# Hand-synchronised gated cross-attention and ternary FFN kernel: semaphore bookkeeping in the mask-compaction prologue, the weight statistics and the constant fills

A Trainium2 kernel in raw Bass, reviewed for correctness before it was run.

## The reference

~~~python
import numpy as np
import jax
import jax.numpy as jnp
def _softmax(x, axis=-1):
    return jax.nn.softmax(x, axis=axis)
def _gelu(x):
    return jax.nn.gelu(x, approximate=True)
def _silu(x):
    return jax.nn.silu(x)
def _sigmoid(x):
    return jax.nn.sigmoid(x)
def _layernorm(x, axis=-1, eps=1e-05):
    m = jnp.mean(x, axis=axis, keepdims=True)
    v = jnp.var(x, axis=axis, keepdims=True)
    return (x - m) / jnp.sqrt(v + eps)
def _scatter_add(tgt, idx, src, axis=0):
    return tgt.at[idx].add(src)
def _segment_sum(src, seg, n):
    return jax.ops.segment_sum(src, seg, n)
kernel_name = 'mk_flamingo_gated_d1_seqx_r4_e0b8fb'
def setup_inputs(seed: int=0):
    np.random.seed(seed)
    _w = jnp.asarray
    def _rec_inputs():
        import jax
        import jax.numpy as jnp
        _rk = jax.random.key(seed)
        x = -0.000125 + 0.9999 * jax.random.normal(jax.random.fold_in(_rk, 1), (8, 512, 512), jnp.float32)
        _lenS = 512 - jax.random.randint(jax.random.fold_in(_rk, 7), (8,), 0, max(1, 512 // 4) + 1, jnp.int32)
        _lenS2 = 1601 - jax.random.randint(jax.random.fold_in(_rk, 8), (8,), 0, max(1, 1601 // 4) + 1, jnp.int32)
        _ctx_2048P = jax.random.normal(jax.random.fold_in(_rk, 11), (8, 16, 512), jnp.float32)
        _ctx_2048c = jax.random.dirichlet(jax.random.fold_in(_rk, 511), 0.3 * jnp.ones((16,), jnp.float32), (8, 1601))
        _ctx_2048t = jnp.einsum('bsk,bkd->bsd', _ctx_2048c, _ctx_2048P)
        _ctx_2048t = _ctx_2048t * jax.lax.rsqrt(jnp.mean(jnp.square(_ctx_2048t)) + 1e-12) * 0.953939
        ctx_2048 = -0.000514642 + 1.00011 * (_ctx_2048t + 0.3 * jax.random.normal(jax.random.fold_in(_rk, 611), (8, 1601, 512), jnp.float32))
        _validS = jnp.arange(512)[None, :] < _lenS[:, None]
        _validS2 = jnp.arange(1601)[None, :] < _lenS2[:, None]
        _causal = jnp.tril(jnp.ones((512, 512), dtype=bool))
        mask_BxS2_bk0 = jnp.logical_not(jnp.broadcast_to(_validS2[:, :], (8, 1601)))
        _g = jax.random.normal(jax.random.fold_in(_rk, 9001), (2, 1), jnp.float32)
        _g = jnp.sign(_g) * jnp.maximum(jnp.abs(_g), 1.0) + (_g == 0) * 1.0
        g_xattn = _g[0]
        g_ffn = _g[1]
        return (x, ctx_2048, mask_BxS2_bk0, g_xattn, g_ffn)
    x, ctx_2048, mask_BxS2_bk0, g_xattn, g_ffn = _rec_inputs()
    def _L0_xattn_setup():
        import jax, jax.numpy as jnp
        import numpy as np
        key = jax.random.key(seed)
        k1, k2, k3 = jax.random.split(key, 3)
        B, S, D, M = (8, 512, 512, 128)
        hidden_states = jax.random.normal(k1, (B, S, D), dtype=jnp.float32)
        memory_tokens = jax.random.normal(k2, (B, M, D), dtype=jnp.float32)
        memory_mask = jax.random.randint(k3, (B, M), 0, 2).astype(jnp.bool_)
        return {'hidden_states': hidden_states, 'memory_tokens': memory_tokens, 'memory_mask': memory_mask}
    _L0_xattn_all = _L0_xattn_setup()
    _L0_xattn_in = {k: v for k, v in _L0_xattn_all.items() if k in ()}
    del _L0_xattn_all
    def _L0_ffn_setup():
        import jax, jax.numpy as jnp
        import numpy as np
        EPS = 1e-05
        def _quant_weight(w):
            scale = jnp.mean(jnp.abs(w)) + EPS
            wq = jnp.clip(jnp.round(w / scale), -1.0, 1.0)
            return (wq, scale)
        def _quant_act(x):
            s = jnp.max(jnp.abs(x), axis=-1, keepdims=True) / 127.0 + EPS
            xq = jnp.clip(jnp.round(x / s), -128.0, 127.0)
            return (xq, s)
        def _qlinear(x, w):
            wq, ws = _quant_weight(w)
            xq, xs = _quant_act(x)
            y = jnp.einsum('bsi,oi->bso', xq, wq)
            return y * xs * ws
        key = jax.random.key(seed)
        k1, k2, k3, k4 = jax.random.split(key, 4)
        H, I = (512, 2048)
        x = jax.random.normal(k1, (4, 1024, H), dtype=jnp.float32)
        w_gate = jax.random.normal(k2, (I, H), dtype=jnp.float32) * (1.0 / np.sqrt(H))
        w_up = jax.random.normal(k3, (I, H), dtype=jnp.float32) * (1.0 / np.sqrt(H))
        w_down = jax.random.normal(k4, (H, I), dtype=jnp.float32) * (1.0 / np.sqrt(I))
        return {'x': x, 'w_gate': w_gate, 'w_up': w_up, 'w_down': w_down}
    _L0_ffn_all = _L0_ffn_setup()
    _L0_ffn_in = {k: v for k, v in _L0_ffn_all.items() if k in ('w_gate', 'w_up', 'w_down')}
    del _L0_ffn_all
    return {'x': x, 'ctx_2048': ctx_2048, 'mask_BxS2_bk0': mask_BxS2_bk0, 'g_xattn': g_xattn, 'g_ffn': g_ffn, 'L0_ffn_w_gate': _L0_ffn_in['w_gate'], 'L0_ffn_w_up': _L0_ffn_in['w_up'], 'L0_ffn_w_down': _L0_ffn_in['w_down']}
def reference(x, ctx_2048, mask_BxS2_bk0, g_xattn, g_ffn, L0_ffn_w_gate, L0_ffn_w_up, L0_ffn_w_down):
    import jax
    import jax.numpy as jnp
    def _L0_xattn_ref(hidden_states, memory_tokens, memory_mask):
        import jax, jax.numpy as jnp
        import numpy as np
        B, S, D = hidden_states.shape
        scale = 1.0 / jnp.sqrt(jnp.asarray(D, hidden_states.dtype))
        scores = jnp.einsum('bsd,bmd->bsm', hidden_states, memory_tokens) * scale
        neg_inf = jnp.asarray(-1e+30, scores.dtype)
        scores = jnp.where(memory_mask[:, None, :], scores, neg_inf)
        attn = jax.nn.softmax(scores, axis=-1)
        readout = jnp.einsum('bsm,bmd->bsd', attn, memory_tokens)
        valid_b = jnp.any(memory_mask, axis=-1)
        out = jnp.where(valid_b[:, None, None], readout, jnp.zeros_like(readout))
        return out
    def _L0_ffn_ref(x, w_gate, w_up, w_down):
        import jax, jax.numpy as jnp
        import numpy as np
        EPS = 1e-05
        def _quant_weight(w):
            scale = jnp.mean(jnp.abs(w)) + EPS
            wq = jnp.clip(jnp.round(w / scale), -1.0, 1.0)
            return (wq, scale)
        def _quant_act(x):
            s = jnp.max(jnp.abs(x), axis=-1, keepdims=True) / 127.0 + EPS
            xq = jnp.clip(jnp.round(x / s), -128.0, 127.0)
            return (xq, s)
        def _qlinear(x, w):
            wq, ws = _quant_weight(w)
            xq, xs = _quant_act(x)
            y = jnp.einsum('bsi,oi->bso', xq, wq)
            return y * xs * ws
        gate = jax.nn.silu(_qlinear(x, w_gate))
        up = _qlinear(x, w_up)
        return _qlinear(gate * up, w_down)
    x = x + jnp.tanh(g_xattn[0]) * _L0_xattn_ref(_layernorm(x, axis=-1), ctx_2048, mask_BxS2_bk0)
    x = x + jnp.tanh(g_ffn[0]) * _L0_ffn_ref(_layernorm(x, axis=-1), L0_ffn_w_gate, L0_ffn_w_up, L0_ffn_w_down)
    return x
_drawn_inputs = setup_inputs
def setup_inputs(seed=0):
    import zlib
    import numpy as np
    out = dict(_drawn_inputs(seed))
    spreads = {}
    factors = {}
    for name, (base, spread) in spreads.items():
        noise = np.random.default_rng([zlib.crc32(name.encode()), seed]).standard_normal(out[name].shape)
        drawn = base * np.exp(spread * noise) if base else spread * noise
        out[name] = jnp.asarray(drawn.astype(out[name].dtype))
    for name, factor in factors.items():
        out[name] = (out[name] * factor).astype(out[name].dtype)
    return out
~~~

## The kernel before

This version failed with a data race:

~~~text
RaceCondition: Single-core race (core 0)
READ(S) without proper synchronization with prior op WRITE(S) which is DVE instruction #10, but this READ is only synchronized with DVE instructions through #9.
Prior Instruction I-11643 : DVE TensorTensor wait:S[c_v]>=9 out=[dt.float32@S_set:[[6656, 128], [1, 169]]] in=[dt.float32@pf_set:[[208, 128], [0, 13], [1, 13]], dt.float32@slotc_set:[[13, 128], [1, 13], [0, 13]]] op=AluOpType.is_equal 
Current Instruction I-11652 : DVE TensorTensor wait:S[c_v]>=9 out=[dt.float32@S_set+1536:[[6656, 128], [1, 169]]] in=[dt.float32@S_set:[[6656, 128], [1, 169]], dt.float32@mT_set:[[104, 128], [0, 13], [1, 13]]] op=AluOpType.mult  update:S[c_v]++1
~~~

~~~python
from contextlib import ExitStack
import concourse.bass as bass
from concourse import mybir
F32 = mybir.dt.float32
F32R = mybir.dt.float32r
BF16 = mybir.dt.bfloat16
I32 = mybir.dt.int32
U8 = mybir.dt.uint8
ALU = mybir.AluOpType
ACT = mybir.ActivationFunctionType
AX = mybir.AxisListType
NB = 8
NT = 4
T = NB * NT
D = 512
DC = D // 128
M = 1601
NS = 13
HEAD = M - 12 * 128
I = 2048
EPS = 1e-5
SCALE = float(D) ** -0.5
NEG = 1e30
MAGIC = 12582912.0
GUESS = 1597463007.0
class Sem:
    def __init__(self, h):
        self.h, self.n = h, 0
class Queues:
    def __init__(self, names):
        self.q = {n: [] for n in names}
        self.open = {n: [] for n in names}
        self.live = {}
    def op(self, eng, fn, waits=(), inc=None, by=1):
        def run(e):
            for s, v in waits:
                if v > 0:
                    e.wait_ge(s.h, v)
            ins = fn(e)
            if inc is not None:
                ins.then_inc(inc.h, by)
        self.q[eng].append(run)
        if inc is not None:
            inc.n += by
    def plain(self, eng, fn):
        self.q[eng].append(fn)
    def begin(self, eng, j):
        def run(e):
            cm = e.If(self.live[eng] > j)
            cm.__enter__()
            self.open[eng].append(cm)
        self.q[eng].append(run)
    def other(self, eng, body):
        def close(e):
            self.open[eng].pop().__exit__(None, None, None)
            cm = e.Else()
            cm.__enter__()
            self.open[eng].append(cm)
        def end(e):
            self.open[eng].pop().__exit__(None, None, None)
        self.q[eng].append(close)
        body()
        self.q[eng].append(end)
def flamingo(nc, x, ctxt, mask, gx, gf, wg_d, wu_d, wd_d, ident_d, lower_d, slots_d, rows_d, out):
    ctx_rows = ctxt.rearrange("b m d -> (b m) d")
    x_t = x.rearrange("b (t p) d -> b p t d", p=128)
    out_t = out.rearrange("b (t p) d -> (b t) p d", p=128)
    with ExitStack() as ctx:
        def sb(name, shape, dt):
            return ctx.enter_context(nc.sbuf_tensor(name, shape, dt))
        def sem(name):
            return Sem(ctx.enter_context(nc.semaphore(name)))
        xr = sb("xr", [128, T, D], F32)
        wg = sb("wg", [128, 16, DC, 128], BF16)
        wu = sb("wu", [128, 16, DC, 128], BF16)
        wd = sb("wd", [128, 16, D], BF16)
        S = sb("S", [128, NS, 512], F32)
        kr1 = sb("kr1", [128, 2, D], F32)
        kr2 = sb("kr2", [128, 2, D], F32)
        wqn = sb("wqn", [128, 2048], BF16)
        junk = sb("junk", [128, 2048], BF16)
        dg = sb("dg", [128, NT, 128], F32)
        xn = sb("xn", [128, 2, D], F32)
        ident = sb("ident", [128, 128], F32)
        ones = sb("ones", [128, 128], F32)
        onesr = sb("onesr", [128, 2], F32R)
        mk = sb("mk", [104, 128], U8)
        fl = sb("fl", [104, 1], F32)
        slotc = sb("slotc", [128, NS], F32)
        mT = sb("mT", [128, NB, NS], F32)
        pf = sb("pf", [128, 2, NB, NS], F32)
        bias = sb("bias", [128, NB * NS], F32)
        rI = sb("rI", [1, NB * NS], I32)
        nI = sb("nI", [1, NB], I32)
        vld = sb("vld", [128, NB], F32)
        g2 = sb("g2", [1, 2], F32)
        tg = sb("tg", [128, 2], F32)
        mx = sb("mx", [128, NB, NT, NS], F32)
        bmx = sb("bmx", [128, NT], F32)
        bst = sb("bst", [128, NT, 6], F32)
        mv = sb("mv", [128, 2, NT, 2], F32)
        nw = sb("nw", [128, 4, NT], F32)
        rst = sb("rst", [128, 2, NT], F32)
        fo = sb("fo", [128, 2, NT], F32)
        wacc = sb("wacc", [128, 12], F32)
        wsum = sb("wsum", [128, 3], F32)
        wtot = sb("wtot", [128, 3], F32)
        ws = sb("ws", [128, 3], F32)
        thr = sb("thr", [128, 3, 2], F32)
        cw = sb("cw", [128, 3], F32)
        am = sb("am", [128, T], F32)
        xs = sb("xs", [128, T], F32)
        xi = sb("xi", [128, T], F32)
        sg_ = sb("sg_", [128, T, 2], F32)
        hm = sb("hm", [128, T], F32)
        hs = sb("hs", [128, T], F32)
        hi = sb("hi", [128, T], F32)
        hf = sb("hf", [128, T], F32)
        magic = sb("magic", [128, 2], F32)
        P = ctx.enter_context(nc.psum_tensor("P", [128, 8, 512], F32))
        with ExitStack() as part:
            def sb(name, shape, dt):
                return part.enter_context(nc.sbuf_tensor(name, shape, dt))
            xT = sb("xT", [128, 2, DC, 512], F32R)
            xTh, xTl = xT[:, 0], xT[:, 1]
            kTh = sb("kTh", [128, 2, DC, 128], F32R)
            kTl = sb("kTl", [128, 2, DC, 128], F32R)
            knh = sb("knh", [128, 2, D], F32R)
            knl = sb("knl", [128, 2, D], F32R)
            ph = sb("ph", [128, 2, 512], F32R)
            pl = sb("pl", [128, 2, 512], F32R)
        with ExitStack() as part:
            hq = sb("hq", [128, 2, 2048], BF16)
            hqT = sb("hqT", [128, 2, 16, 128], BF16)
        Sf = S[:, :, :].rearrange("p a b -> p (a b)")
        E = Sf[:, 0:NB * NS * NS].rearrange("p (b j c) -> p b j c", b=NB, j=NS)
        EM = Sf[:, 1536:1536 + NB * NS * NS].rearrange("p (b j c) -> p b j c", b=NB, j=NS)
        ER = Sf[0:1, 3072:3072 + NB * NS * NS].rearrange("p (b j c) -> p b j c", b=NB, j=NS)
        fb = Sf[0:104, 4608:4736]
        mkf = Sf[0:104, 4736:4864]
        lower = Sf[0:104, 4864:5072]
        rowc = Sf[0:1, 5072:5176]
        rS = Sf[0:1, 5176:5280]
        mS = Sf[:, 5280:5384]
        h = Sf[:, 0:4096].rearrange("p (r n) -> p r n", r=2)
        sg = Sf[:, 4096:6144].rearrange("p (r n) -> p r n", r=4)
        xq = wqn[:, 0:1024].rearrange("p (r n) -> p r n", r=2)
        xqT = junk[:, 0:1536].rearrange("p (r c n) -> p r c n", r=3, c=DC)
        O = [0, 1, 2, 3]
        KT, ST, TB, SUM = 4, [5, 7], 6, 7
        c_in, c_mk0, c_mk, c_g = sem("c_in"), sem("c_mk0"), sem("c_mk"), sem("c_g")
        c_one = sem("c_one")
        c_v, c_pe = sem("c_v"), sem("c_pe")
        c_tab, c_tg = sem("c_tab"), sem("c_tg")
        s_x = [sem(f"s_x{b}") for b in range(NB)]
        s_wl = [sem(f"s_wl{c}") for c in range(4)]
        s_ab, s_ws, s_wa, s_wq, s_wt, s_vw = (sem(n) for n in ("s_ab", "s_ws", "s_wa", "s_wq", "s_wt", "s_vw"))
        s_st_, s_pn, s_rs = sem("s_st_"), sem("s_pn"), sem("s_rs")
        s_xn = sem("s_xn")
        s_kt, s_h, s_l = sem("s_kt"), sem("s_h"), sem("s_l")
        s_k1 = [sem(f"s_k1_{j}") for j in range(NS)]
        s_k2 = [sem(f"s_k2_{j}") for j in range(NS)]
        s_qk, s_ss, s_tt, s_mx = (sem(n) for n in ("s_qk", "s_ss", "s_tt", "s_mx"))
        s_bx, s_dg, s_bm = sem("s_bx"), sem("s_dg"), sem("s_bm")
        s_kc, s_kn, s_sub, s_ex, s_pc, s_p, s_pv = (
            sem(n) for n in ("s_kc", "s_kn", "s_sub", "s_ex", "s_pc", "s_p", "s_pv"))
        s_fi, s_fin = sem("s_fi"), sem("s_fin")
        b_v, b_xn, b_xi, b_xr, b_xq = (sem(n) for n in ("b_v", "b_xn", "b_xi", "b_xr", "b_xq"))
        b_xt = [sem(f"b_xt{i}") for i in range(3)]
        b_g, b_u, b_sg, b_hh, b_hm, b_hr, b_hq = (
            sem(n) for n in ("b_g", "b_u", "b_sg", "b_hh", "b_hm", "b_hr", "b_hq"))
        b_ht = [sem(f"b_ht{i}") for i in range(2)]
        b_d, b_y = sem("b_d"), sem("b_y")
        s_out = sem("s_out")
        Q = Queues(["sp", "act", "dve", "pe", "pool"])
        op = Q.op
        op("sp", lambda e: e.dma_start(ident[:, :], ident_d), inc=c_in, by=16)
        op("sp", lambda e: e.dma_start(lower[:, :], lower_d), inc=c_in, by=16)
        op("sp", lambda e: e.dma_start(slotc[:, :], slots_d), inc=c_in, by=16)
        op("sp", lambda e: e.dma_start(rowc[:, :], rows_d), inc=c_in, by=16)
        op("sp", lambda e: e.dma_start(xr[:, 0:NT, :], x_t[0]), inc=s_x[0], by=16)
        def stage(c):
            return xr[:, 16 + 4 * c:20 + 4 * c, :]
        def stage_rows(c):
            return stage(c).rearrange("p t d -> p (t d)")
        def load_chunk(k):
            m, c = divmod(k, 4)
            if m < 2:
                w = (wg_d, wu_d)[m][512 * c:512 * c + 512, :].rearrange("(t p) d -> p t d", p=128)
                dst = stage(c)
            else:
                w, dst = wd_d[128 * c:128 * c + 128, :], stage_rows(c)
            op("sp", lambda e: e.dma_start(dst, w), waits=[(s_wq, k - 3)], inc=s_wl[c], by=16)
        for k in range(4):
            load_chunk(k)
        op("pool", lambda e: e.memset(mk[:, :], 0), inc=c_mk0)
        op("pool", lambda e: e.memset(ones[:, :], 1.0), inc=c_one)
        op("pool", lambda e: e.memset(mx[:, :, :, :], -3e38), inc=c_one)
        op("pool", lambda e: e.memset(magic[:, 0:1], MAGIC), inc=c_one)
        op("pool", lambda e: e.memset(magic[:, 1:2], -MAGIC), inc=c_one)
        for b in range(NB):
            op("act", lambda e, b=b: e.dma_start(
                mk[12 * b:12 * b + 12, :], mask[b, HEAD:M].rearrange("(c m) -> c m", m=128)),
               waits=[(c_mk0, 1)] if b == 0 else [], inc=c_mk, by=16)
        op("act", lambda e: e.dma_start(mk[96:104, 0:HEAD], mask[:, 0:HEAD]), inc=c_mk, by=16)
        op("act", lambda e: e.dma_start(g2[:, 0:1], gx.rearrange("(a n) -> a n", a=1)), inc=c_g, by=16)
        op("act", lambda e: e.dma_start(g2[:, 1:2], gf.rearrange("(a n) -> a n", a=1)), inc=c_g, by=16)
        def dv(fn, waits=()):
            op("dve", fn, waits=list(waits) + [(c_v, c_v.n)], inc=c_v)
        dv(lambda e: e.tensor_copy(mkf[:, :], mk[:, :]), [(c_mk, 144)])
        dv(lambda e: e.tensor_reduce(fl[:, :], mkf[:, :], AX.X, ALU.max))
        dv(lambda e: e.tensor_scalar(fb, ones[0:104, :], fl[:, 0:1], None, ALU.mult), [(c_one, 1)])
        op("pe", lambda e: e.transpose(P[:, TB, 0:104], mkf[:, :], ident[0:104, 0:104]),
           waits=[(c_v, 3), (c_in, 64)], inc=c_pe)
        op("pe", lambda e: e.matmul(P[:, 5, 0:208], fb, lower[:, :], start=True, stop=True), inc=c_pe)
        op("pe", lambda e: e.matmul(P[:, 7, 0:2], ones[0:1, :], g2[:, :], start=True, stop=True),
           waits=[(c_g, 32)], inc=c_pe)
        op("act", lambda e: e.activation(tg[:, :], P[:, 7, 0:2], ACT.Tanh), waits=[(c_pe, 3)], inc=c_tg)
        op("act", lambda e: e.activation(onesr[:, :], ones[:, 0:2], ACT.Copy), waits=[(c_one, 1)], inc=c_tg)
        dv(lambda e: e.tensor_copy(mT[:, :, 0:12], P[:, TB, 0:96].rearrange("p (b c) -> p b c", b=NB)), [(c_pe, 1)])
        dv(lambda e: e.tensor_copy(mT[:, :, 12], P[:, TB, 96:104]))
        dv(lambda e: e.tensor_copy(pf[:, :, :, :], P[:, 5, 0:208].rearrange("p (a b c) -> p a b c", a=2, b=NB)),
           [(c_pe, 2)])
        dv(lambda e: e.tensor_scalar(vld[:, :], pf[:, 0, :, 12], 1.0, tg[:, 0:1], ALU.min, ALU.mult), [(c_tg, 1)])
        dv(lambda e: e.tensor_copy(nI[:, :], pf[0:1, 0, :, 12]))
        dv(lambda e: e.tensor_tensor(pf[:, 0], pf[:, 0], pf[:, 1], ALU.mult))
        for b in range(NB):
            op("dve", lambda e, b=b: e.tensor_tensor(
                E[:, b], pf[:, 0, b, :].unsqueeze(1).broadcast_to([128, NS, NS]),
                slotc[:, :].unsqueeze(2).broadcast_to([128, NS, NS]), ALU.is_equal),
               waits=[(c_v, c_v.n)] if b == 0 else [])
        for b in range(NB):
            dv(lambda e, b=b: e.tensor_tensor(
                EM[:, b], E[:, b], mT[:, b, :].unsqueeze(1).broadcast_to([128, NS, NS]), ALU.mult))
        for b in range(NB):
            dv(lambda e, b=b: e.tensor_tensor(
                ER[:, b], E[0:1, b],
                rowc[:, NS * b:NS * b + NS].unsqueeze(1).broadcast_to([1, NS, NS]), ALU.mult))
        dv(lambda e: e.tensor_reduce(mS[:, :], EM.rearrange("p b j c -> p (b j) c"), AX.X, ALU.add))
        dv(lambda e: e.tensor_reduce(rS[:, :], ER.rearrange("p b j c -> p (b j) c"), AX.X, ALU.add))
        dv(lambda e: e.tensor_scalar(bias[:, :], mS[:, :], 1.0, NEG, ALU.subtract, ALU.mult))
        op("dve", lambda e: e.tensor_copy(rI[:, :], rS[:, :]), waits=[(c_v, c_v.n)], inc=c_tab)
        def load_live(eng, b):
            def run(e):
                e.wait_ge(c_tab.h, 1)
                Q.live[eng] = e.value_load(nI[0:1, b:b + 1], min_val=0, max_val=NS)
            Q.plain(eng, run)
        def fill(eng, sems, count):
            def run(e):
                e.drain().then_inc(sems[0].h, count)
                for s in sems[1:]:
                    e.sem_inc(s.h, count)
            Q.plain(eng, run)
        norms = [0]
        def stats(b, ready):
            r = norms[0] % 2
            norms[0] += 1
            free = norms[0] - 2
            for t in range(NT):
                op("dve", lambda e, t=t: e.bn_stats(bst[:, t, :], xr[:, NT * b + t, :]),
                   waits=ready if t == 0 else [], inc=s_st_)
            for t in range(NT):
                op("dve", lambda e, t=t: e.bn_aggr(mv[:, r, t, :], bst[:, t, :]),
                   waits=[(s_st_, s_st_.n)] if t == 0 else [], inc=s_st_ if t < NT - 1 else s_st_)
            done = s_st_.n
            def pn(fn, first=False, inc=None):
                op("pool", fn, waits=[(s_st_, done), (s_rs, free)] if first else [(s_pn, s_pn.n)],
                   inc=inc or s_pn)
            v, y, a = nw[:, 0, :], nw[:, 1, :], nw[:, 2, :]
            pn(lambda e: e.tensor_scalar(v, mv[:, r, :, 1], EPS, None, ALU.add), first=True)
            pn(lambda e: e.tensor_scalar(y.bitcast(I32), v.bitcast(I32), -0.5, GUESS, ALU.mult, ALU.add))
            for it in range(3):
                pn(lambda e: e.tensor_tensor(a, y, y, ALU.mult))
                pn(lambda e: e.tensor_tensor(a, a, v, ALU.mult))
                pn(lambda e: e.tensor_scalar(a, a, -0.5, 1.5, ALU.mult, ALU.add))
                if it < 2:
                    pn(lambda e: e.tensor_tensor(y, y, a, ALU.mult))
                else:
                    pn(lambda e: e.tensor_tensor(rst[:, r, :], y, a, ALU.mult), inc=s_rs)
            return r, s_rs.n
        def weight_abs(m):
            for c in range(4):
                op("act", lambda e, c=c: e.activation(junk[:, :], stage_rows(c), ACT.Abs,
                                                      accum_out=wacc[:, 4 * m + c:4 * m + c + 1]),
                   waits=[(s_wl[c], 16 * (m + 1))], inc=s_ab)
        def weight_scale(m):
            op("dve", lambda e: e.tensor_reduce(wsum[:, m:m + 1], wacc[:, 4 * m:4 * m + 4], AX.X, ALU.add),
               waits=[(s_ab, 4 * m + 4)], inc=s_ws)
            op("pool", lambda e: e.partition_all_reduce(wtot[:, m:m + 1], wsum[:, m:m + 1], 128,
                                                        bass.bass_isa.ReduceOp.add),
               waits=[(s_ws, m + 1)], inc=s_wa)
        def weight_thresholds(m):
            op("dve", lambda e: e.tensor_scalar(ws[:, m:m + 1], wtot[:, m:m + 1], 2.0 ** -20, EPS, ALU.mult, ALU.add),
               waits=[(s_wa, m + 1)], inc=s_vw)
            op("dve", lambda e: e.tensor_scalar(thr[:, m, 0:1], ws[:, m:m + 1], 0.5, None, ALU.mult),
               waits=[(s_vw, s_vw.n)])
            op("dve", lambda e: e.tensor_scalar(thr[:, m, 1:2], ws[:, m:m + 1], -0.5, None, ALU.mult))
            if m < 2:
                op("dve", lambda e: e.tensor_scalar(cw[:, m:m + 1], ws[:, m:m + 1], -1.0, None, ALU.mult), inc=s_vw)
            else:
                op("dve", lambda e: e.tensor_scalar(cw[:, m:m + 1], ws[:, m:m + 1], tg[:, 1:2], -1.0, ALU.mult, ALU.mult),
                   inc=s_vw)
        def weight_quant(k):
            m, c = divmod(k, 4)
            op("dve", lambda e: e.tensor_scalar(wqn[:, :], stage_rows(c), thr[:, m, 0:1], None, ALU.is_gt),
               waits=[(s_vw, s_vw.n), (s_wt, 16 * k)], inc=s_vw)
            op("dve", lambda e: e.scalar_tensor_tensor(wqn[:, :], stage_rows(c), thr[:, m, 1:2], wqn[:, :],
                                                       ALU.is_lt, ALU.subtract),
               waits=[(s_vw, s_vw.n)], inc=s_wq)
            if m < 2:
                dst = (wg, wu)[m][:, 4 * c:4 * c + 4].rearrange("p t c i -> p (t c) i")
            else:
                dst = wd[:, :, 128 * c:128 * c + 128]
            op("sp", lambda e: e.dma_start_transpose(dst, wqn[:, :]), waits=[(s_wq, k + 1)], inc=s_wt, by=16)
            if k + 4 < 12:
                load_chunk(k + 4)
        def split_transposed(src, waits_pe, dst_h, dst_l, waits_act):
            def tr(e):
                for c in range(DC):
                    ins = e.transpose(P[:, KT, 128 * c:128 * c + 128], src[:, 128 * c:128 * c + 128], ident[:, :])
                return ins
            ps = P[:, KT, :].rearrange("p (c n) -> p c n", c=DC)
            op("pe", tr, waits=waits_pe + [(s_l, s_l.n)], inc=s_kt)
            op("act", lambda e: e.activation(dst_h, ps, ACT.Copy), waits=[(s_kt, s_kt.n)] + waits_act, inc=s_h)
            op("dve", lambda e: e.tensor_tensor(dst_l, ps, dst_h.bitcast(F32), ALU.subtract),
               waits=[(s_h, s_h.n)], inc=s_l)
        def queries(b, r, ready):
            for t in range(NT):
                i = NT * b + t
                op("dve", lambda e, t=t, i=i: e.tensor_scalar(
                    xn[:, i % 2, :], xr[:, i, :], mv[:, r, t, 0:1], rst[:, r, t:t + 1], ALU.subtract, ALU.mult),
                   waits=[(s_rs, ready), (s_kt, xn_read.get(i - 2, 0))], inc=s_xn)
                split_transposed(xn[:, i % 2, :], [(s_xn, s_xn.n)],
                                 xTh[:, :, 128 * t:128 * t + 128], xTl[:, :, 128 * t:128 * t + 128],
                                 [(s_qk, NS * b)])
                xn_read[i] = s_kt.n
        xn_read = {}
        def fill_loads(sems, b, j):
            def run(e):
                for s in sems[j:]:
                    if b:
                        e.wait_ge(s.h, 16 * b)
                    e.sem_inc(s.h, 16)
            Q.plain("sp", run)
        def load_rows(b, j, ring, waits, s):
            def run(e):
                e.wait_ge(c_tab.h, 1)
                for w, v in waits:
                    if v > 0:
                        e.wait_ge(w.h, v)
                row = e.value_load(rI[0:1, NS * b + j:NS * b + j + 1], min_val=0, max_val=NB * M - 128)
                e.dma_start(ring[:, j % 2, :], ctx_rows[bass.ds(row, 128), :]).then_inc(s.h, 16)
            Q.plain("sp", run)
        def scores(b):
            n0 = NS * b
            for e_ in ("sp", "pe", "act", "dve"):
                load_live(e_, b)
            base = s_kt.n
            tr_done = lambda j: base + j + 1
            def qk(j):
                def run(e):
                    k = 0
                    for c in range(DC):
                        for kk, xx in ((kTh, xTh), (kTh, xTl), (kTl, xTh)):
                            ins = e.matmul(P[:, ST[j % 2], :], kk[:, j % 2, c, :], xx[:, c, :],
                                           start=(k == 0), stop=(k == 3 * DC - 1))
                            k += 1
                    return ins
                op("pe", run, waits=[(s_l, base + j + 1), (s_ss, n0 + max(j - 1, 0)), (s_fin, b if j == 1 else 0)],
                   inc=s_qk)
            def store(j):
                op("act", lambda e: e.activation(S[:, j, :], P[:, ST[j % 2], :], ACT.Identity,
                                                 bias=bias[:, n0 + j:n0 + j + 1], scale=SCALE),
                   waits=[(s_qk, n0 + j + 1), (s_p, n0)], inc=s_ss)
            def tr(j):
                def run(e):
                    for t in range(NT):
                        ins = e.transpose(P[:, TB, 128 * t:128 * t + 128], S[:, j, 128 * t:128 * t + 128], ident[:, :])
                    return ins
                op("pe", run, waits=[(s_ss, n0 + j + 1), (s_mx, n0 + j), (s_sub, n0)], inc=s_tt)
            def peak(j):
                op("dve", lambda e: e.tensor_reduce(mx[:, b, :, j], P[:, TB, :].rearrange("p (t m) -> p t m", t=NT),
                                                    AX.X, ALU.max),
                   waits=[(s_tt, n0 + j + 1), (c_one, 3)], inc=s_mx)
            def tail(eng, j):
                if eng == "pe":
                    qk(j - 1)
                    if j >= 2:
                        tr(j - 2)
                    tr(j - 1)
                    sems = [s_kt, s_qk, s_tt]
                elif eng == "act":
                    store(j - 1)
                    sems = [s_h, s_ss]
                elif eng == "dve":
                    if j >= 2:
                        peak(j - 2)
                    peak(j - 1)
                    sems = [s_l, s_mx]
                else:
                    if j < NS:
                        fill_loads(s_k1, b, j)
                    return
                if j < NS:
                    fill(eng, sems, NS - j)
            at = {}
            for j in range(NS):
                if j:
                    for e_ in ("sp", "pe", "act", "dve"):
                        Q.begin(e_, j)
                load_rows(b, j, kr1, [(s_kt, tr_done(j - 2) if j >= 2 else (b > 0) * (base - NT))], s_k1[j])
                split_transposed(kr1[:, j % 2, :], [(s_k1[j], 16 * (b + 1)), (c_in, 64)],
                                 kTh[:, j % 2], kTl[:, j % 2], [(s_qk, n0 + max(j - 1, 0))])
                if j >= 1:
                    qk(j - 1)
                    store(j - 1)
                if j >= 2:
                    tr(j - 2)
                    peak(j - 2)
            for e_ in ("pe", "act", "dve", "sp"):
                tail(e_, NS)
            ends = [(s, s.n) for s in (s_kt, s_h, s_l, s_qk, s_ss, s_tt, s_mx)]
            for j in range(NS - 1, 0, -1):
                for e_ in ("pe", "act", "dve", "sp"):
                    Q.other(e_, lambda: tail(e_, j))
            s_kt.n = s_h.n = s_l.n = base + NS
            for s in (s_qk, s_ss, s_tt, s_mx):
                s.n = n0 + NS
        def peaks(b):
            n1 = NS * (b + 1)
            op("dve", lambda e: e.tensor_reduce(bmx[:, :], mx[:, b, :, :], AX.X, ALU.max),
               waits=[(s_mx, n1)], inc=s_bx)
            for t in range(NT):
                op("dve", lambda e, t=t: e.tensor_scalar(dg[:, t, :], ident[:, :], bmx[:, t:t + 1], None, ALU.mult),
                   waits=[(s_bx, b + 1), (s_bm, b)] if t == 0 else [], inc=s_dg)
            op("pe", lambda e: e.matmul(P[:, TB, :], ones[:, :], dg[:, :, :].rearrange("p t n -> p (t n)"),
                                        start=True, stop=True),
               waits=[(s_dg, NT * (b + 1)), (c_one, 1)], inc=s_bm)
        def values(b):
            n0 = NS * b
            load_live("pool", b)
            ENG = ("sp", "pool", "dve", "act", "pe")
            def keys(j):
                op("pool", lambda e: e.tensor_copy(knh[:, j % 2, :], kr2[:, j % 2, :]),
                   waits=[(s_k2[j], 16 * (b + 1)), (s_pv, n0 + max(j - 1, 0))], inc=s_kc)
                op("pool", lambda e: e.tensor_tensor(knl[:, j % 2, :], kr2[:, j % 2, :],
                                                     knh[:, j % 2, :].bitcast(F32), ALU.subtract),
                   waits=[(s_kc, n0 + j + 1)], inc=s_kn)
            def sub(j):
                op("dve", lambda e: e.tensor_tensor(S[:, j, :], S[:, j, :], P[:, TB, :], ALU.subtract),
                   waits=[(s_bm, b + 1), (s_ss, n0 + j + 1)], inc=s_sub)
            def exp(j):
                op("act", lambda e: e.activation(S[:, j, :], S[:, j, :], ACT.Exp),
                   waits=[(s_sub, n0 + j + 1)], inc=s_ex)
            def parts(j):
                op("dve", lambda e: e.tensor_copy(ph[:, j % 2, :], S[:, j, :]),
                   waits=[(s_ex, n0 + j + 1), (s_pv, n0 + max(j - 1, 0))], inc=s_pc)
                op("dve", lambda e: e.tensor_tensor(pl[:, j % 2, :], S[:, j, :], ph[:, j % 2, :].bitcast(F32),
                                                    ALU.subtract),
                   waits=[(s_pc, n0 + j + 1)], inc=s_p)
            def pv(j):
                def run(e):
                    for t in range(NT):
                        a, z = ph[:, j % 2, 128 * t:128 * t + 128], pl[:, j % 2, 128 * t:128 * t + 128]
                        for k, (w, v) in enumerate(((a, knh), (a, knl), (z, knh))):
                            e.matmul(P[:, O[t], :], w, v[:, j % 2, :], start=(j == 0 and k == 0), stop=(k == 2),
                                     skip_group_check=True)
                            if k != 1:
                                ins = e.matmul(P[:, SUM, 2 * t:2 * t + 2], w, onesr[:, :],
                                               start=(j == 0 and k == 0 and t == 0), stop=(k == 2),
                                               skip_group_check=True)
                    return ins
                op("pe", run, waits=[(s_p, n0 + j + 1), (s_kn, n0 + j + 1), (s_fin, b), (s_ss, n0 + NS), (c_tg, 2)],
                   inc=s_pv)
            def tail(eng, j):
                if eng == "dve":
                    parts(j - 1)
                sems = {"dve": [s_sub, s_pc, s_p], "act": [s_ex], "pool": [s_kc, s_kn], "pe": [s_pv]}
                if j < NS:
                    if eng == "sp":
                        fill_loads(s_k2, b, j)
                    else:
                        fill(eng, sems[eng], NS - j)
            for j in range(NS):
                if j:
                    for e_ in ENG:
                        Q.begin(e_, j)
                load_rows(b, j, kr2, [(s_kn, n0 + max(j - 1, 0))], s_k2[j])
                keys(j)
                sub(j)
                exp(j)
                if j >= 1:
                    parts(j - 1)
                pv(j)
            for e_ in ENG:
                tail(e_, NS)
            for j in range(NS - 1, 0, -1):
                for e_ in ENG:
                    Q.other(e_, lambda: tail(e_, j))
            for s in (s_sub, s_pc, s_p, s_ex, s_kc, s_kn, s_pv):
                s.n = n0 + NS
        def readout(b):
            op("dve", lambda e: e.reciprocal(fo[:, 0, :], P[:, SUM, 0:2 * NT].rearrange("p (t a) -> p t a", a=2)[:, :, 0]),
               waits=[(s_pv, NS * (b + 1)), (s_fin, b)], inc=s_fi)
            op("dve", lambda e: e.tensor_scalar(fo[:, 1, :], fo[:, 0, :], vld[:, b:b + 1], None, ALU.mult),
               waits=[(s_fi, s_fi.n)], inc=s_fi)
            for t in range(NT):
                i = NT * b + t
                op("dve", lambda e, t=t, i=i: e.scalar_tensor_tensor(
                    xr[:, i, :], P[:, O[t], :], fo[:, 1, t:t + 1], xr[:, i, :], ALU.mult, ALU.add),
                   waits=[(s_fi, s_fi.n)] if t == 0 else [], inc=s_fin if t == NT - 1 else None)
        def load_x(b):
            op("sp", lambda e: e.dma_start(xr[:, NT * b:NT * b + NT, :], x_t[b]),
               waits=[(s_wq, 5 + b)] if b >= 4 else [], inc=s_x[b], by=16)
        load_x(1)
        r, ready = stats(0, [(s_x[0], 16)])
        for b in range(NB):
            queries(b, r, ready)
            if b < 3:
                weight_abs(b)
            scores(b)
            if b < 3:
                weight_scale(b)
            peaks(b)
            if b < 3:
                weight_thresholds(b)
            if b + 2 < 4:
                load_x(b + 2)
            values(b)
            if b < 3:
                for c in range(4):
                    weight_quant(4 * b + c)
            if b >= 2 and b + 2 < NB:
                load_x(b + 2)
            readout(b)
            if b + 1 < NB:
                r, ready = stats(b + 1, [(s_x[b + 1], 16)])
        norm = {}
        def group(g):
            norm[g] = stats(g, [(s_fin, g + 1)])
        def pre_norm(i):
            g, t = divmod(i, NT)
            r, ready = norm[g]
            op("dve", lambda e: e.tensor_scalar(xn[:, i % 2, :], xr[:, i, :], mv[:, r, t, 0:1], rst[:, r, t:t + 1],
                                                ALU.subtract, ALU.mult),
               waits=[(s_rs, ready), (s_kt, s_kt.n), (b_xq, i - 1)], inc=b_xn)
        def pre_max(i):
            op("dve", lambda e: e.tensor_reduce(am[:, i:i + 1], xn[:, i % 2, :], AX.X, ALU.max,
                                                apply_absolute_value=True),
               waits=[(b_xn, i + 1)], inc=b_v)
        def pre_scale(i):
            op("dve", lambda e: e.tensor_scalar(xs[:, i:i + 1], am[:, i:i + 1], 1.0 / 127.0, EPS, ALU.mult, ALU.add),
               waits=[(b_v, b_v.n)], inc=b_v)
        def pre_inv(i):
            op("dve", lambda e: e.reciprocal(xi[:, i:i + 1], xs[:, i:i + 1]), waits=[(b_v, b_v.n)], inc=b_xi)
            op("dve", lambda e: e.tensor_scalar(sg_[:, i, :], cw[:, 0:2], xs[:, i:i + 1], None, ALU.mult),
               waits=[(s_vw, s_vw.n)], inc=b_xi)
        def pre_round(i):
            op("act", lambda e: e.activation(xn[:, i % 2, :], xn[:, i % 2, :], ACT.Identity, bias=magic[:, 0:1],
                                             scale=xi[:, i:i + 1]),
               waits=[(b_xi, 2 * i + 2), (c_one, 5)], inc=b_xr)
        def pre_cast(i):
            op("dve", lambda e: e.tensor_scalar(xq[:, i % 2, :], xn[:, i % 2, :], MAGIC, None, ALU.subtract),
               waits=[(b_xr, i + 1), (s_wt, s_wt.n)] + ([(b_xt[(i - 2) % 3], 16 * ((i - 2) // 3 + 1))] if i >= 2 else []),
               inc=b_xq)
        def pre_turn(i):
            op("sp", lambda e: e.dma_start_transpose(xqT[:, i % 3], xq[:, i % 2, :]),
               waits=[(b_xq, i + 1), (s_ab, 12), (b_u, 4 * (i - 2))], inc=b_xt[i % 3], by=16)
        def gate_up(i, q):
            n = 4 * i + q
            for w, bank, s in ((wg, n % 3, b_g), (wu, 3 + n % 3, b_u)):
                def run(e, w=w, bank=bank):
                    for c in range(DC):
                        ins = e.matmul(P[:, bank, :], xqT[:, i % 3, c, :], w[:, 4 * q:4 * q + 4, c, :],
                                       start=(c == 0), stop=(c == DC - 1))
                    return ins
                waits = [(b_xt[i % 3], 16 * (i // 3 + 1)), (s_wt, s_wt.n), (s_fin, NB)]
                waits.append((b_sg, n - 2) if s is b_g else (b_hh, n - 2))
                op("pe", run, waits=waits, inc=s)
        def silu(i, q):
            n = 4 * i + q
            op("act", lambda e: e.activation(sg[:, n % 4, :], P[:, n % 3, :], ACT.Silu, scale=sg_[:, i, 0:1]),
               waits=[(b_g, n + 1), (b_hh, n - 3), (b_xi, 2 * i + 2)], inc=b_sg)
        def hidden(i, q):
            n = 4 * i + q
            op("dve", lambda e: e.scalar_tensor_tensor(h[:, i % 2, 512 * q:512 * q + 512], P[:, 3 + n % 3, :],
                                                       sg_[:, i, 1:2], sg[:, n % 4, :], ALU.mult, ALU.mult),
               waits=[(b_u, n + 1), (b_sg, n + 1), (b_hq, i - 1)], inc=b_hh)
        def hid_max(i):
            op("dve", lambda e: e.tensor_reduce(hm[:, i:i + 1], h[:, i % 2, :], AX.X, ALU.max,
                                                apply_absolute_value=True),
               waits=[(b_hh, 4 * i + 4)], inc=b_hm)
            op("dve", lambda e: e.tensor_scalar(hs[:, i:i + 1], hm[:, i:i + 1], 1.0 / 127.0, EPS, ALU.mult, ALU.add),
               waits=[(b_hm, b_hm.n)], inc=b_hm)
            op("dve", lambda e: e.reciprocal(hi[:, i:i + 1], hs[:, i:i + 1]), waits=[(b_hm, b_hm.n)], inc=b_hm)
            op("dve", lambda e: e.tensor_scalar(hf[:, i:i + 1], hs[:, i:i + 1], cw[:, 2:3], None, ALU.mult), inc=b_hm)
            op("dve", lambda e: e.tensor_scalar(h[:, i % 2, :], h[:, i % 2, :], hi[:, i:i + 1], MAGIC,
                                                ALU.mult, ALU.add),
               waits=[(b_hm, b_hm.n)], inc=b_hr)
        def hid_cast(i):
            op("act", lambda e: e.activation(hq[:, i % 2, :], h[:, i % 2, :], ACT.Identity, bias=magic[:, 1:2]),
               waits=[(b_hr, i + 1)] + ([(b_ht[i % 2], 16 * (i // 2))] if i >= 2 else []), inc=b_hq)
        def hid_turn(i):
            op("sp", lambda e: e.dma_start_transpose(hqT[:, i % 2], hq[:, i % 2, :]),
               waits=[(b_hq, i + 1), (b_d, i - 1)], inc=b_ht[i % 2], by=16)
        def down(i):
            def run(e):
                for c in range(16):
                    ins = e.matmul(P[:, 6 + i % 2, :], hqT[:, i % 2, c, :], wd[:, c, :], start=(c == 0), stop=(c == 15))
                return ins
            op("pe", run, waits=[(b_ht[i % 2], 16 * (i // 2 + 1)), (b_y, i - 1)], inc=b_d)
        def store(i):
            op("dve", lambda e: e.scalar_tensor_tensor(xr[:, i, :], P[:, 6 + i % 2, :], hf[:, i:i + 1], xr[:, i, :],
                                                       ALU.mult, ALU.add),
               waits=[(b_d, i + 1)], inc=b_y)
            op("sp", lambda e: e.dma_start(out_t[i], xr[:, i, :]), waits=[(b_y, i + 1)], inc=s_out, by=16)
        group(0)
        for i in range(2):
            pre_norm(i)
            pre_max(i)
            pre_scale(i)
            pre_inv(i)
            pre_round(i)
            pre_cast(i)
            pre_turn(i)
        for i in range(T + 2):
            live, nxt = i < T, i + 2 < T
            if i % 4 == 1 and i // 4 + 1 < NB:
                group(i // 4 + 1)
            for q in range(4):
                if live:
                    gate_up(i, q)
                    silu(i, q)
                if q == 1 and 1 <= i <= T:
                    hid_cast(i - 1)
                    hid_turn(i - 1)
                if live:
                    hidden(i, q)
                if nxt:
                    (pre_norm, pre_max, pre_scale, pre_inv)[q](i + 2)
            if nxt:
                pre_round(i + 2)
            if i >= 2:
                down(i - 2)
            if live:
                hid_max(i)
            if nxt:
                pre_cast(i + 2)
                pre_turn(i + 2)
            if i >= 2:
                store(i - 2)
        Q.plain("sp", lambda e: e.wait_ge(s_out.h, 16 * T))
        block = ctx.enter_context(nc.Block())
        def play(name):
            def run(e):
                for f in Q.q[name]:
                    f(e)
            return run
        block.sync(play("sp"))
        block.gpsimd(play("pool"))
        block.scalar(play("act"))
        block.vector(play("dve"))
        block.tensor(play("pe"))
def kernel(x, ctx_2048, mask_BxS2_bk0, g_xattn, g_ffn, L0_ffn_w_gate, L0_ffn_w_up, L0_ffn_w_down):
    import numpy as np
    import concourse.bacc as bacc
    from concourse.bass_utils import run_bass_kernel_spmd
    nc = bacc.Bacc("TRN2", target_bir_lowering=False, num_devices=1)
    where = [(12 * b + c if c < 12 else 96 + b) for b in range(NB) for c in range(NS)]
    lower = np.zeros((104, 2, NB, NS), np.float32)
    for b in range(NB):
        for c in range(NS):
            lower[where[NS * b + c], 1, b, c] = 1
            lower[where[NS * b + c], 0, b, c:] = 1
    starts = [b * M + (HEAD + 128 * c if c < 12 else 0) for b in range(NB) for c in range(NS)]
    arrays = {
        "in_x": x, "in_ctx": ctx_2048, "in_mask": mask_BxS2_bk0,
        "in_gx": g_xattn, "in_gf": g_ffn, "in_wg": L0_ffn_w_gate, "in_wu": L0_ffn_w_up, "in_wd": L0_ffn_w_down,
        "in_ident": np.eye(128, dtype=np.float32),
        "in_lower": lower.reshape(104, 208),
        "in_slots": np.tile(np.arange(1, NS + 1, dtype=np.float32), (128, 1)),
        "in_rows": np.array([starts], np.float32),
    }
    arrays = {k: np.ascontiguousarray(a) for k, a in arrays.items()}
    args = [nc.dram_tensor(k, a.shape, mybir.dt.from_np(a.dtype), kind="ExternalInput").ap() for k, a in arrays.items()]
    out = nc.dram_tensor("out_0", (NB, 512, D), F32, kind="ExternalOutput").ap()
    flamingo(nc, *args, out)
    return run_bass_kernel_spmd(nc, [arrays], core_ids=[0]).results[0]["out_0"]
~~~

## The change

The kernel finds which 128-row context chunks have any attended row, compacts them into slots, and runs split float32r attention over the live slots only. It then applies a gated FFN with ternary weights and int8 activations. This revision makes each slot-table product count on `c_v`, so the masked products wait once for the whole equality table instead of draining after every instruction. It also orders the absolute-value passes that share `junk`, and sets the `c_one` waits to the number of constant fills that are issued.

~~~diff
--- before.py
+++ after.py
@@ -227,16 +227,17 @@
         for b in range(NB):
             op("dve", lambda e, b=b: e.tensor_tensor(
                 E[:, b], pf[:, 0, b, :].unsqueeze(1).broadcast_to([128, NS, NS]),
                 slotc[:, :].unsqueeze(2).broadcast_to([128, NS, NS]), ALU.is_equal),
-               waits=[(c_v, c_v.n)] if b == 0 else [])
+               waits=[(c_v, c_v.n)] if b == 0 else [], inc=c_v)
         for b in range(NB):
-            dv(lambda e, b=b: e.tensor_tensor(
-                EM[:, b], E[:, b], mT[:, b, :].unsqueeze(1).broadcast_to([128, NS, NS]), ALU.mult))
+            op("dve", lambda e, b=b: e.tensor_tensor(
+                EM[:, b], E[:, b], mT[:, b, :].unsqueeze(1).broadcast_to([128, NS, NS]), ALU.mult),
+               waits=[(c_v, c_v.n)] if b == 0 else [], inc=c_v)
         for b in range(NB):
-            dv(lambda e, b=b: e.tensor_tensor(
+            op("dve", lambda e, b=b: e.tensor_tensor(
                 ER[:, b], E[0:1, b],
-                rowc[:, NS * b:NS * b + NS].unsqueeze(1).broadcast_to([1, NS, NS]), ALU.mult))
+                rowc[:, NS * b:NS * b + NS].unsqueeze(1).broadcast_to([1, NS, NS]), ALU.mult), inc=c_v)
         dv(lambda e: e.tensor_reduce(mS[:, :], EM.rearrange("p b j c -> p (b j) c"), AX.X, ALU.add))
         dv(lambda e: e.tensor_reduce(rS[:, :], ER.rearrange("p b j c -> p (b j) c"), AX.X, ALU.add))
         dv(lambda e: e.tensor_scalar(bias[:, :], mS[:, :], 1.0, NEG, ALU.subtract, ALU.mult))
         op("dve", lambda e: e.tensor_copy(rI[:, :], rS[:, :]), waits=[(c_v, c_v.n)], inc=c_tab)
@@ -281,9 +282,9 @@
         def weight_abs(m):
             for c in range(4):
                 op("act", lambda e, c=c: e.activation(junk[:, :], stage_rows(c), ACT.Abs,
                                                       accum_out=wacc[:, 4 * m + c:4 * m + c + 1]),
-                   waits=[(s_wl[c], 16 * (m + 1))], inc=s_ab)
+                   waits=[(s_wl[c], 16 * (m + 1)), (s_ab, s_ab.n)], inc=s_ab)
         def weight_scale(m):
             op("dve", lambda e: e.tensor_reduce(wsum[:, m:m + 1], wacc[:, 4 * m:4 * m + 4], AX.X, ALU.add),
                waits=[(s_ab, 4 * m + 4)], inc=s_ws)
             op("pool", lambda e: e.partition_all_reduce(wtot[:, m:m + 1], wsum[:, m:m + 1], 128,
@@ -380,9 +381,9 @@
                 op("pe", run, waits=[(s_ss, n0 + j + 1), (s_mx, n0 + j), (s_sub, n0)], inc=s_tt)
             def peak(j):
                 op("dve", lambda e: e.tensor_reduce(mx[:, b, :, j], P[:, TB, :].rearrange("p (t m) -> p t m", t=NT),
                                                     AX.X, ALU.max),
-                   waits=[(s_tt, n0 + j + 1), (c_one, 3)], inc=s_mx)
+                   waits=[(s_tt, n0 + j + 1), (c_one, 2)], inc=s_mx)
             def tail(eng, j):
                 if eng == "pe":
                     qk(j - 1)
                     if j >= 2:
@@ -557,9 +558,9 @@
                waits=[(s_vw, s_vw.n)], inc=b_xi)
         def pre_round(i):
             op("act", lambda e: e.activation(xn[:, i % 2, :], xn[:, i % 2, :], ACT.Identity, bias=magic[:, 0:1],
                                              scale=xi[:, i:i + 1]),
-               waits=[(b_xi, 2 * i + 2), (c_one, 5)], inc=b_xr)
+               waits=[(b_xi, 2 * i + 2), (c_one, 4)], inc=b_xr)
         def pre_cast(i):
             op("dve", lambda e: e.tensor_scalar(xq[:, i % 2, :], xn[:, i % 2, :], MAGIC, None, ALU.subtract),
                waits=[(b_xr, i + 1), (s_wt, s_wt.n)] + ([(b_xt[(i - 2) % 3], 16 * ((i - 2) // 3 + 1))] if i >= 2 else []),
                inc=b_xq)
~~~

## The check

The check is the build for the chip, then a run in the instruction-level simulator with its race detector on. The run must end, and the outputs must be finite and agree with the reference within bounds. The ways it can end:

A. it passes
B. a data race: two accesses to the same memory (SBUF, PSUM or DRAM) that nothing orders, a PSUM bank conflict among them
C. a semaphore race: a wait that different increments can meet, or an increment or clear that is not ordered with a wait and can change what the wait sees
D. deadlock or hang: instructions wait on each other for ever, whether the build finds the cycle, the simulator stops, or the run times out
E. NaN or inf turns up in an output or on the way
F. wrong values: finite, but they differ from the reference by more than the check allows
G. a read of memory that was never written or still holds another tile's data, or an access out of bounds
H. the build refuses the kernel: no space, an operand or instruction that the hardware rules do not allow, or a check of the builder such as low-precision accumulation
I. the chip stops the program with an error

## The review, before the run

**Prologue.** Nine increments precede the equality table. The eight `E` writes now carry `inc=c_v` and take the count to 17. `EM` at `b == 0` waits for 17, so all of `E` is complete before any product reads it. Later `EM` and all `ER` instructions follow that wait on the same engine, and they end at 25 and 33. The `mS` reduce waits for 33, `rS` for 34 and `bias` for 35. `rI` waits for 36 and raises `c_tab`. The reported race is closed. The views occupy 0–1351, 1536–2887 and 3072–4423 of `Sf`, so they do not overlap.

**`c_one`.** The increments are `ones`, `mx` and two `magic` halves, four in all, because the `mk` fill uses `c_mk0`. `(c_one, 2)` covers `mx` and `(c_one, 4)` covers both halves. The old 5 could never be met.

**`junk`.** `(s_ab, s_ab.n)` orders each write after the previous one. Its later use as `xqT` waits `(s_ab, 12)`.

**Live-slot control flow.** At `tail(j)`, PE has raised `s_kt`, `s_qk` and `s_tt` by j, and the fill adds `NS - j`. ACT and DVE match, and in `values` so do `s_sub`, `s_pc`, `s_p`, `s_ex`, `s_kc`, `s_kn` and `s_pv`. Each compute engine drains before its fill. Build-time counts are reset to `base + NS` and `n0 + NS`. SP fills `s_k1`/`s_k2` only after its first load of the batch has waited on `s_kt` or `s_kn`, so earlier waiters are past. Later batches never wait on a value inside a jump.

**PSUM.**
- Bank 4: PE waits for `s_l`; ACT and DVE read in turn through `s_h`.
- Banks 5 and 7: `qk(j)` waits for `store(j-2)`. Bank 7 is also `SUM`, guarded by `s_fin` at j = 1 and by `(s_ss, n0 + NS)` in `pv`.
- Bank 6: `tr` waits for `s_mx` and the previous batch's `s_sub`; the maximum broadcast follows `s_dg`.
- `SUM` has one `start` per batch. The other three column pairs overwrite because that start clears the bank's bits, the first idiom in the Trainium skill's "PSUM — Partial Sum Buffer".
- FFN: banks 0–2 wait `b_sg`, 3–5 wait `b_hh`, 6–7 wait `b_y`, each with the right distance.

**SBUF reuse.** `xn`, `kr1`, `kr2`, `knh` and `ph` wait for the reader two uses back. Weight staging lies in `xr[:, 16:32]`; `load_x(4..7)` waits `s_wq` at 9–12, the last quantisation of that stage. `hq`/`hqT` alias `xT`, but their writers follow the final `s_fin` through DVE. `S` becomes `h` and `sg` only after attention ends.

**Same-engine reads on DVE.** `mv` is covered through `s_rs`, `thr` through the later `cw` increment, `sg_` through `b_sg`, and `hf` through the `b_hm` wait before rounding.

**Deadlock.** In `scores`, ACT's copy j needs `qk(j-2)`, and PE's `tr(j-2)` needs `store(j-2)`; both are issued a trip earlier. In the FFN, `down(i-2)` needs a transpose from trip i-1. No cycle was found. `s_out` reaches 512.

**Indices and numerics.** The largest row start is 7·1601 + 65 + 1408 = 12680, equal to `NB * M - 128`. Unused `mx` slots hold -3e38. A fully masked batch gives a finite softmax multiplied by `vld` = 0. Negated ternary weights cancel against `cw = -ws`. MAGIC rounding is half-even, as in the reference.

**Least trusted.** The drain-and-fill branches deserve the least trust: they have not run yet and depend on how the detector credits `drain` and `sem_inc`. Next is the Pool inverse square root, which needs the `I32` bitcast multiplied by -0.5 in fp32. No line was found to break either.

Chances: A 0.52, B 0.15, C 0.07, D 0.06, E 0.04, F 0.09, G 0.04, H 0.01, I 0.02.

Forecast: A

## The result

The version passed the check.

## Why

The earlier run decides the first place. It stopped on a read of `S` at offset 0, the `E` block, by an instruction that writes at offset 1536, the `EM` block. Both instructions carried `wait:S[c_v]>=9`. Nine `dv` calls come before the table, and the eight `E` writes had no increment, so no value of `c_v` raised before the first product could stand for "`E` is complete".

Now each `E` write has `inc=c_v` and the count reaches 17. The first `EM` waits for 17 through `waits=[(c_v, c_v.n)] if b == 0 else []`. The other `EM` and all `ER` instructions stand behind it on DVE and read nothing newer than `E`. They raise the count to 25 and 33, and the reduce into `mS` waits for 33. Whether the `ER` loop needs its own `inc=c_v` is not run: without it the `rS` reduce would still wait for the increment of the `mS` reduce, which comes after `ER` on DVE.

**Constant fills.** Pool raises `c_one` four times: `ones`, `mx` and the two halves of `magic`. Now `pre_round` waits for 4 and `peak` for 2. The old 5 was out of reach and would have stopped ACT at its first `pre_round`. The old 3 could be reached and asked for one fill more than `peak` needs. Neither is shown failing, since the earlier run stopped at the race.

**Scratch `junk`.** Twelve ACT passes write it. `(s_ab, s_ab.n)` makes each wait for the one before, and `pre_turn` waits `(s_ab, 12)` before it reuses the bytes as `xqT`. Whether the old form would have been reported is not run.

**Skipped trips.** `tail(eng, j)` finishes the pending slot, then `fill(eng, sems, NS - j)` raises the rest, so every batch ends 13 higher whatever the live count. A fill one short would leave a later wait short of its total, such as `(s_mx, n1)` in `peaks`.

The inputs printed above exercise this path. The mask is true only from `_lenS2` on, which is at least 1601 − 400 = 1201. Chunk 8 starts at 65 + 1024 = 1089 and ends at 1217, so only chunks 8 to 11 can be live. With those inputs no batch has more than four live slots, so every batch takes an `Else` no deeper than `j` = 4.

**Bank 7.** It holds odd score slots and the softmax sums. `qk(1)` waits `(s_fin, b)`, and `pv` waits `(s_ss, n0 + NS)`. The first keeps the next batch's scores off sums that `readout` has not read; DVE also raises the `s_l` counts that `qk(1)` waits for after `readout`, so what its removal alone would do is not shown. The single `start` at `j == 0 and k == 0 and t == 0` clears the bank once; one per `t` would make slot 1 of the three earlier column pairs overwrite slot 0's sum instead of adding to it.

**Staging in `xr`.** `load_x(4)` to `load_x(7)` wait for `s_wq` 9 to 12, the last quantisation of each stage.

**Numbers.** The pass covers the split products, the Pool inverse square root and the negated ternary weights cancelled by `cw`.

**Not settled.** With those inputs, trips 4 to 12 and the full `tail(eng, NS)` never execute, so their waits rest on reading alone. The pass does not tell which of the four edits were needed beyond the `E` increments, nor the numerical margin.

## On a chip

Not run on a chip. In `fill`, only the first semaphore is raised by `e.drain().then_inc(...)`; the others use a bare `e.sem_inc`, and the Trainium skill's "PSUM — Partial Sum Buffer" says that an increment on a sequencer-only instruction is no completion signal. Whether a `sem_inc` placed after a drain always waits for that drain is left open by the page and by the simulator pass.

## The review in hindsight

The forecast was right. The deciding step was the count through the prologue: nine increments, 17 after `E`, 25 and 33 after the products, with the waits for 17 and 33 matched to them. The four `c_one` fills were matched the same way, and the bank 7 sharing was closed with two quoted waits.

One point could have gone further. The review gave the drain-and-fill branches the least trust and left it there. The reference bounds the attended rows to the last 400, so at most four slots are live and those branches run in every batch; trips 4 to 12 cannot run, and trip 3 runs only in a batch with more than 384 attended rows. That calculation needed only the printed inputs. It would have moved the remaining doubt to whether the fills balance, which the review had already counted as `NS - j`.

## What to carry to other kernels

When instructions on one engine share a counting semaphore, check that each awaited value needs an increment by the producer, or by a later instruction of that engine that completes after it: a wait that earlier increments already meet proves nothing about the write. When a wait uses a literal number, count the increments that exist, because a literal above the total can never be met. When a kernel skips work at run time, work out from the inputs which branches a pass really executes before trusting the others.
